# A change to a kernel

A Trainium2 kernel in Tile for eight cores. Each change is traced through the code before it is run; then its result is given, and at the end why.

## The inputs

From the reference program:

~~~python
kernel_name = 'mk_seq_postln_d1_jaxref_r8_4fed11'
~~~

The reference program's inputs, by name, type and shape, before any split over the cores:

~~~text
L0_attn_x: bfloat16 [4, 512, 256]
L0_attn_W_in: bfloat16 [256, 512]
L0_attn_conv_w: bfloat16 [256, 256, 4]
L0_attn_conv_b: bfloat16 [256]
L0_attn_W_x: bfloat16 [256, 160]
L0_attn_W_dt: bfloat16 [128, 256]
L0_attn_b_dt: bfloat16 [256]
L0_attn_A_log: bfloat16 [256, 16]
L0_attn_D: bfloat16 [256]
L0_attn_W_out: bfloat16 [256, 256]
L0_ffn_w_router: bfloat16 [256]
L0_ffn_wq: bfloat16 [256, 2048]
L0_ffn_bq: bfloat16 [2048]
L0_ffn_wk: bfloat16 [256, 1024]
L0_ffn_bk: bfloat16 [1024]
L0_ffn_wv: bfloat16 [256, 1024]
L0_ffn_bv: bfloat16 [1024]
L0_ffn_wo: bfloat16 [2048, 256]
L0_ffn_w_gate: bfloat16 [256, 1024]
L0_ffn_w_up: bfloat16 [256, 1024]
L0_ffn_w_down: bfloat16 [1024, 256]
L0_ffn_ln1_w: bfloat16 [256]
L0_ffn_ln2_w: bfloat16 [256]
~~~

## The kernel

This version passes the check below.

~~~python
import math
import numpy as np
import concourse.bass as bass
from concourse import mybir
from concourse.libnrt import PhysicalAddress, get_dma_mask_from_physical, logical_to_physical_core_id
F32, F16, BF, U32 = mybir.dt.float32, mybir.dt.float16, mybir.dt.bfloat16, mybir.dt.uint32
A = mybir.AluOpType
AF = mybir.ActivationFunctionType
X = mybir.AxisListType.X
EIGHT = ("core_a", "core_b", "hbm")
def input_shard_spec():
    return {
        "L0_attn_x": (("core_a", "core_b"), None, None),
        "L0_attn_W_dt": (None, "hbm"),
        "L0_attn_b_dt": ("hbm",),
        "L0_attn_A_log": ("hbm", None),
        "L0_attn_D": ("hbm",),
        "L0_ffn_wq": (None, EIGHT),
        "L0_ffn_bq": (EIGHT,),
        "L0_ffn_wk": (None, EIGHT),
        "L0_ffn_bk": (EIGHT,),
        "L0_ffn_wv": (None, EIGHT),
        "L0_ffn_bv": (EIGHT,),
    }
C_I, C_Z, C_IOTA, C_IOTB, C_TCOL, C_BAT, C_I2 = 0, 128, 376, 440, 504, 508, 516
C_END = 580
CH = [(0, 128), (128, 256), (384, 128)]
def _const16():
    p = np.arange(128)
    c = np.zeros((128, C_END), np.float32)
    c[:, C_I:C_I + 128] = np.eye(128)
    c[p, C_Z + 120 + p // 16] = 1.0
    c[:, C_IOTA:C_IOTA + 64] = np.arange(64)[None, :]
    c[:, C_IOTB:C_IOTB + 64] = 511 - 2 * np.arange(64)[None, :]
    c[:, C_TCOL:C_TCOL + 4] = p[:, None] + 128 * np.arange(4)[None, :]
    c[:, C_I2:C_I2 + 64] = (p[:, None] % 64 == np.arange(64)[None, :])
    c[:, C_BAT:C_BAT + 8] = 512 * (np.arange(8) // 2)[None, :]
    return c.astype(np.float16)
def _trig():
    inv = 1.0 / 10000.0 ** (np.arange(0, 128, 2, dtype=np.float32) / np.float32(128))
    ang = np.arange(512, dtype=np.float32)[:, None] * inv.astype(np.float32)
    return np.concatenate([np.cos(ang), np.cos(ang), np.sin(ang), np.sin(ang)], -1).astype(np.float16)
def kernel(tc, ins, outs):
    nc = tc.nc
    ve, sc, pe, gp, sp = nc.vector, nc.scalar, nc.tensor, nc.gpsimd, nc.sync
    out = outs[0][:, :, :].flatten_outer_dims()
    W = {k: ins[k][tuple(slice(None) for _ in ins[k].shape)] for k in ins}
    cst_d = nc.inline_tensor(_const16(), name="cst16")
    eye_d = nc.inline_tensor(np.eye(128, dtype=np.float32), name="eye32")
    trig_d = nc.inline_tensor(_trig(), name="trig16")
    ENG = mybir.EngineType
    with (
        tc.sbuf_pool(name="w", bufs=1) as wp,
        tc.sbuf_pool(name="t", bufs=2) as tp,
        tc.psum_pool(name="ps", bufs=1) as pp,
    ):
        def psum(tag, bufs):
            return pp.tile([128, 512], F32, tag=tag, bufs=bufs, name=f"ps_{tag}")
        def psA():
            return psum("A", 2)
        def psB():
            return psum("B", 4)
        def psO():
            return psum("O", 1)
        def T(shape, dt, name):
            return wp.tile(list(shape), dt, name=name)
        yall0 = T([128, 8, CH[0][1]], F16, "yall0")
        yp = {c: T([128, CH[c][1]], F16, f"yp{c}") for c in (1, 2)}
        ball = [T([128, 8, 128 if n_ == 128 else 256], BF, f"ball{c}") for c, (_, n_) in enumerate(CH)]
        xg = T([128, 8, 130], F16, "xg")
        aall = T([128, 8, 64], BF, "aall")
        fall = T([128, 2, 256], BF, "fall")
        xn = T([128, 4, 256], BF, "xn")
        cw = T([128, 2, 1024], BF, "cw")
        cst = T([128, C_END], F16, "cst")
        win = T([128, 2, 512], BF, "win")
        wx = T([128, 2, 160], BF, "wx")
        wdt = T([128, 128], BF, "wdt")
        wout = T([128, 2, 256], BF, "wout")
        rowsL = T([32, 128], BF, "rowsL")
        alog = T([128, 2, 16], BF, "alog")
        cbr = T([128, 256], BF, "cbr")
        bvr = T([128, 128], BF, "bvr")
        dbc = T([128, 128], BF, "dbc")
        I32 = T([128, 128], F32, "I32")
        wrb = T([128, 256], BF, "wrb")
        zz = T([128, 256], F16, "zz")
        ve.memset(zz[:], 0.0)
        bdr2 = T([128, 2, 2, 64], BF, "bdr2")
        ve.memset(cbr[:], 0.0)
        ve.memset(bdr2[:], 0.0)
        ve.memset(bvr[:], 0.0)
        onesr = T([128, 256], F16, "onesr")
        ve.memset(onesr[:], 1.0)
        ve.memset(rowsL[:], 0.0)
        cwv = W["L0_attn_conv_w"].rearrange("(h o) i k -> h o (i k)", h=2)
        xv = W["L0_attn_x"][0].rearrange("(i p) c -> p i c", p=128)
        winv = W["L0_attn_W_in"].rearrange("(h p) c -> p h c", p=128)
        sp.dma_start(out=cst[:, 0:C_I + 128], in_=cst_d[:, 0:C_I + 128])
        sc.dma_start(out=xn[:, 0, :], in_=xv[:, 0, :])
        sc.dma_start(out=cw[:, 0, :], in_=cwv[0])
        sp.dma_start(out=win[:, :, 0:256], in_=winv[:, :, 0:256])
        sp.dma_start(out=cw[:, 1, :], in_=cwv[1])
        sc.preload_act_table_set("natural_log_exp_and_others")
        for j in range(2):
            gp.dma_start(out=alog[64 * j:64 * j + 64], in_=W["L0_attn_A_log"].rearrange("(s p) n -> p s n", p=64))
        gp.dma_start(out=cbr[0:1, :], in_=W["L0_attn_conv_b"][None, :])
        gp.dma_start(out=bdr2[0:1], in_=W["L0_attn_b_dt"].rearrange("(z c) -> z c", z=2)[None, :, None, :].to_broadcast([1, 2, 2, 64]))
        sp.dma_start(out=xn[:, 1:3, :], in_=xv[:, 1:3, :])
        sp.dma_start(out=cst[:, C_I + 128:], in_=cst_d[:, C_I + 128:])
        sp.dma_start(out=wx[:], in_=W["L0_attn_W_x"].rearrange("(h p) c -> p h c", p=128))
        sp.dma_start(out=wdt[:], in_=W["L0_attn_W_dt"][:, :])
        sp.dma_start(out=dbc[:], in_=W["L0_attn_D"][None, :].to_broadcast([128, 128]))
        sp.dma_start(out=xn[:, 3, :], in_=xv[:, 3, :])
        sp.dma_start(out=win[:, :, 256:512], in_=winv[:, :, 256:512])
        sp.dma_start(out=wout[:], in_=W["L0_attn_W_out"].rearrange("(h p) c -> p h c", p=128))
        sp.dma_start(out=I32[:], in_=eye_d[:])
        sp.dma_start(out=wrb[:], in_=W["L0_ffn_w_router"][None, :].to_broadcast([128, 256]))
        row_src = [("L0_ffn_bq", 2), ("L0_ffn_bk", 1), ("L0_ffn_ln1_w", 2), ("L0_ffn_ln2_w", 2), ("L0_ffn_w_router", 2)]
        r0 = {}
        n = 0
        for name, k in row_src:
            r0[name] = n
            sp.dma_start(out=rowsL[n:n + k, :], in_=W[name].rearrange("(k c) -> k c", c=128))
            n += k
        sp.dma_start(out=bvr[0:1, :], in_=W["L0_ffn_bv"][None, :])
        G = T([128, 4, 512], F16, "G")
        sp.dma_start(out=G[:, :, 256:512], in_=trig_d.rearrange("(i p) c -> p i c", p=128))
        wqk = T([128, 2, 3, 128], BF, "wqk")
        wv_ = T([128, 2, 128], BF, "wv_")
        wo = T([128, 16, 256], BF, "wo")
        wg = T([128, 2, 1024], BF, "wg")
        wu = T([128, 2, 1024], BF, "wu")
        wd = T([128, 8, 256], BF, "wd")
        sp.dma_start(out=wqk[:, :, 0:2, :], in_=W["L0_ffn_wq"].rearrange("(h p) (a c) -> p h a c", p=128, a=2))
        sp.dma_start(out=wqk[:, :, 2, :], in_=W["L0_ffn_wk"].rearrange("(h p) c -> p h c", p=128))
        sp.dma_start(out=wv_[:], in_=W["L0_ffn_wv"].rearrange("(h p) c -> p h c", p=128))
        sp.dma_start(out=wo[:], in_=W["L0_ffn_wo"].rearrange("(j p) c -> p j c", p=128))
        sp.dma_start(out=wg[:], in_=W["L0_ffn_w_gate"].rearrange("(h p) c -> p h c", p=128))
        sp.dma_start(out=wu[:], in_=W["L0_ffn_w_up"].rearrange("(h p) c -> p h c", p=128))
        sp.dma_start(out=wd[:], in_=W["L0_ffn_w_down"].rearrange("(j p) c -> p j c", p=128))
        I16 = cst[:, C_I:C_I + 128]
        pid_v = ve.partition_id()
        half_v = ve.snap(pid_v % 2)
        pid_p = pe.partition_id()
        half_p = pe.snap(pid_p % 2)
        oth_p = pe.snap(1 - pid_p % 2)
        bat_p = pe.snap((pid_p // 2) * 2)
        pid_g = gp.partition_id()
        half_g = gp.snap(pid_g % 2)
        def const(v, name):
            t = T([128, 1], F32, name)
            gp.memset(t[:], v)
            return t
        eps5 = const(1e-5, "eps5")
        eps6 = const(1e-6, "eps6")
        epsr = const(1e-11, "epsr")
        epsb = const(2.5e-11, "epsb")
        ones16 = T([128, 128], F16, "ones16")
        gp.memset(ones16[:], 1.0)
        for c in (1, 2):
            gp.memset(yp[c][:], 0.0)
        gp.memset(fall[:], 0.0)
        cT = T([128, 2, 4, 256], F16, "cT")
        cwr = cw[:].rearrange("p h (i k) -> p h i k", k=4)
        E16 = T([128, 2048], F16, "E16")
        EA = T([128, 2048], BF, "EA")
        a32 = T([128, 2, 16], F32, "a32")
        ah = T([128, 2, 16], BF, "ah")
        D2 = T([128, 2, 512], F16, "D2")
        wdt2 = T([128, 2, 2, 64], BF, "wdt2")
        xs = T([128, 2, 512], F16, "xs")
        wxB = T([128, 2, 2, 128], F16, "wxB")
        diagD = T([128, 128], F16, "diagD")
        xT = T([128, 2, 512], BF, "xT")
        xcp = T([128, 2, 516], F16, "xcp")
        gp.memset(xcp[:, :, 0:3], 0.0)
        u = T([128, 2, 512], F16, "u")
        BC = T([128, 2, 512], F16, "BC")
        du = T([128, 512], F16, "du")
        sr = T([128, 512], F16, "sr")
        dAr = {k: [T([128, k, 512 // k + 2], F32, f"dA{k}_{j}") for j in range(4)] for k in (2, 4)}
        bur = {k: [T([128, k, 512 // k + 2], F16, f"bu{k}_{j}") for j in range(4)] for k in (2, 4)}
        HH = [T([128, 16, n_ + 2], F16, f"HH{c}") for c, (_, n_) in enumerate(CH)]
        st = T([128, 4, 6], F32, "st")
        mv = T([128, 4, 2], F32, "mv")
        ow = T([128, 4], F32, "ow")
        lv = T([128, 3, 4], F32, "lv")
        dl = T([128, 2, 4], F32, "dl")
        sg = T([128, 4], F32, "sg")
        nbg = T([128, 4], F32, "nbg")
        rstd = T([128, 4], F32, "rstd")
        rc = T([128, 2, 4], F32, "rc")
        junk = T([128, 4, 256], F32, "junk")
        score = T([128, 4], F32, "score")
        wrf = T([128, 256], F32, "wrf")
        sw = T([128, 1], F32, "sw")
        PX = T([128, 4, 32], F16, "PX")
        vecs = T([128, 32], F32, "vecs")
        vrot = T([128, 32], F32, "vrot")
        wrot = T([128, 2, 3, 128], BF, "wrot")
        rrot = T([32, 128], BF, "rrot")
        wrc = T([128, 2], F16, "wrc")
        iot = T([128, 2, 32], F16, "iot")
        iot4 = T([128, 4, 32], F16, "iot4")
        cnt = T([128, 4, 2], F32, "cnt")
        scale = 1.0 / math.sqrt(128.0)
        scr = T([128, 4], F16, "scr")
        tcol = T([128, 4], F16, "tcol")
        def vec(name, k=0):
            j = r0[name] + k
            return vecs[:, j:j + 1]
        def v2(ap, n):
            return ap[:, 0:2 * n].rearrange("p (h t) -> p h t", h=2)
        def evict(eng, dst, src):
            if eng is sc:
                sc.activation(dst, src, AF.Copy)
            else:
                ve.tensor_copy(dst, src)
        def warm(k, n):
            ps = psB()
            for _ in range(k):
                pe.matmul(ps[:, 0:n], zz[:, 0:128], zz[:, 0:n], start=True, stop=True)
        def conv_weights(oh):
            for ih in range(2):
                ps = psB()
                for k in range(4):
                    pe.matmul(ps[:, k * 128:(k + 1) * 128], cwr[:, oh, ih * 128:(ih + 1) * 128, k], I16, start=True, stop=True)
                evict(sc if ih == 0 else ve, cT[:, ih, :, oh * 128:(oh + 1) * 128], ps[:].rearrange("p (k o) -> p k o", k=4))
        def f1(c, eng, bank=psA):
            t0, n = CH[c]
            ps = bank()
            for h in range(2):
                for i in range(n // 128):
                    pe.matmul(ps[:, h * n + i * 128:h * n + (i + 1) * 128], xn[:, t0 // 128 + i, h * 128:(h + 1) * 128], I16, start=True, stop=True)
            evict(eng, xT[:, :, t0:t0 + n], v2(ps, n))
        def f2(c, bank=psA):
            t0, n = CH[c]
            ps = bank()
            for o in range(2):
                for h in range(2):
                    pe.matmul(ps[:, o * n:(o + 1) * n], win[:, h, o * 128:(o + 1) * 128], xT[:, h, t0:t0 + n], start=(h == 0), stop=(h == 1))
            return lambda eng: evict(eng, xcp[:, :, 3 + t0:3 + t0 + n], v2(ps, n))
        def conv_mms(c, ps):
            t0, n = CH[c]
            for o in range(2):
                first = True
                for h in range(2):
                    for k in range(4):
                        pe.matmul(ps[:, o * n:(o + 1) * n], cT[:, h, k, o * 128:(o + 1) * 128], xcp[:, h, t0 + k:t0 + k + n], start=first, stop=False)
                        first = False
                        yield
                pe.matmul(ps[:, o * n:(o + 1) * n], cbr[:, o * 128:(o + 1) * 128], onesr[:, 0:n], start=False, stop=True)
                yield
        def run(gen, k=99):
            for _ in range(k):
                if next(gen, 1):
                    return
        def silu_a(ps, w, tag):
            e = tp.tile([128, w], F32, tag=tag, name=tag)
            sc.activation(e[:], ps[:, 0:w], AF.Exp, scale=-1.0)
            sc.activation(e[:], e[:], AF.Ln, bias=1.0)
            sc.activation(e[:], e[:], AF.Exp, scale=-1.0)
            return e
        def f3u(c, ps, e):
            t0, n = CH[c]
            ve.tensor_tensor(u[:, :, t0:t0 + n], v2(ps, n), v2(e, n), A.mult)
            return lambda: sc.activation(xs[:, :, t0:t0 + n], v2(ps, n), AF.Copy)
        def f4(c, eng):
            t0, n = CH[c]
            sl = slice(t0, t0 + n)
            ps = psA()
            pb = (psB if c == 0 else psA)()[:, 0:2 * n]
            for h in range(2):
                pe.matmul(ps[:, 0:n], wx[:, h, 0:128], u[:, h, sl], start=(h == 0), stop=(h == 1))
            dt = tp.tile([128, 256], F16, tag="dt", name="dt")
            evict(eng, dt[:, 0:n], ps[:, 0:n])
            def bc_mm():
                for z in range(2):
                    for h in range(2):
                        pe.matmul(pb[:, z * n:(z + 1) * n], wxB[:, h, z, :], u[:, h, sl], start=(h == 0), stop=(h == 1))
            def wdt_mm():
                for z in range(2):
                    o = ps[:, z * n:(z + 1) * n]
                    pe.matmul(o, wdt2[:, z].rearrange("p j c -> p (j c)"), dt[:, 0:n], start=True, stop=False)
                    pe.matmul(o, bdr2[:, z].rearrange("p j c -> p (j c)"), onesr[:, 0:n], start=False, stop=True)
            p = tp.tile([128, 512], F32, tag="p", name="p")
            def softplus():
                sp_exp()
                sp_ln()
            def sp_exp():
                sc.activation(p[:, 0:2 * n], ps[:, 0:2 * n], AF.Exp)
            def sp_ln():
                sc.activation(p[:, 0:2 * n], p[:, 0:2 * n], AF.Ln, bias=1.0)
            def bc():
                sc.activation(BC[:, :, sl], pb.rearrange("p (h t) -> p h t", h=2), AF.Copy)
            def fin():
                ve.scalar_tensor_tensor(D2[:, :, sl], v2(p, n), 20.0, v2(ps, n), A.min, A.max)
                for z in range(2):
                    q = slice(64 * z, 64 * z + 64)
                    ve.tensor_tensor(du[q, sl], D2[q, z, sl], u[q, bass.ds(half_v, 1), sl].rearrange("p a t -> p (a t)"), A.mult)
            return bc_mm, wdt_mm, (sp_exp, sp_ln) if c == 1 else softplus, bc, fin
        def gate(t0, n):
            sl = slice(t0, t0 + n)
            ps = psA()
            for h in range(2):
                pe.matmul(ps[:, 0:n], win[:, h, bass.ds(half_p * 128 + 256, 128)], xT[:, h, sl], start=(h == 0), stop=(h == 1))
            e = silu_a(ps, n, f"eg{n}")
            return lambda: ve.tensor_tensor(sr[:, sl], ps[:, 0:n], e[:], A.mult)
        ybank = psum("Y", 1)
        units = []
        for c, (_, n_) in enumerate(CH):
            units += [(c, g, 512 // n_) for g in range(0, 16, 512 // n_)]
        first = {c: min(i for i, w in enumerate(units) if w[0] == c) for c in range(3)}
        pdu = {}
        dub_ = {}
        hcs = {}
        def ring(i):
            c, g0, k = units[i]
            return dAr[k][i % 4], bur[k][i % 4]
        def bcast(i):
            c, g0, k = units[i]
            t0, n = CH[c]
            sl = slice(t0, t0 + n)
            pd, pu = psB(), psB()
            pdu[i] = (pd, pu)
            for j in range(k):
                g = g0 + j
                pe.matmul(pd[:, j * n:(j + 1) * n], EA[:, g * 128:(g + 1) * 128], D2[:, g // 8, sl], start=True, stop=True)
            for j in range(k):
                g = g0 + j
                pe.matmul(pu[:, j * n:(j + 1) * n], E16[:, g * 128:(g + 1) * 128], du[:, sl], start=True, stop=True)
        on_pool = (3, 11)
        direct = (0, 1)
        def dub_act(i):
            pd, pu = pdu[i]
            if i in direct:
                dub_[i] = pu
            else:
                dub = tp.tile([128, 512], F16, tag="dub", bufs=4, name="dub")
                dub_[i] = dub
                sc.activation(dub[:], pu[:], AF.Copy)
        def da_act(i):
            c, g0, k = units[i]
            sc.activation(ring(i)[0][:, :, 2:], pdu[i][0][:].rearrange("p (j t) -> p j t", j=k), AF.Exp)
        def act(i):
            dub_act(i)
            da_act(i)
        def bu(i):
            c, g0, k = units[i]
            t0, n = CH[c]
            (gp if i in on_pool else ve).tensor_tensor(ring(i)[1][:, :, 2:], dub_[i][:].rearrange("p (j t) -> p j t", j=k),
                             BC[:, 0:1, t0:t0 + n].to_broadcast([128, k, n]), A.mult)
        def carry(i):
            c, g0, k = units[i]
            if c:
                gp.tensor_copy(ring(i)[1][:, :, 1], HH[c - 1][:, g0:g0 + k, CH[c - 1][1] + 1])
        def scan(i):
            c, g0, k = units[i]
            f = lambda ap: ap.rearrange("p j t -> p (j t)")
            dA, bu_ = ring(i)
            ve.tensor_tensor_scan(f(HH[c][:, g0:g0 + k, :]), f(dA[:]), f(bu_[:]), 0.0, A.mult, A.add)
        def hc(i, eng=None):
            c, g0, k = units[i]
            t0, n = CH[c]
            h = tp.tile([128, 512], F16, tag="hc", bufs=6, name="hc")
            hcs[i] = h
            (eng or gp).tensor_tensor(h[:].rearrange("p (j t) -> p j t", j=k), HH[c][:, g0:g0 + k, 2:],
                                      BC[:, 1:2, t0:t0 + n].to_broadcast([128, k, n]), A.mult)
        def nsum(i):
            c, g0, k = units[i]
            t0, n = CH[c]
            y = ybank[:, t0:t0 + n]
            if g0 == 0:
                pe.matmul(y, diagD[:], u[:, bass.ds(half_p, 1), t0:t0 + n].rearrange("p a t -> p (a t)"), start=True, stop=False)
            for j in range(k):
                g = g0 + j
                pe.matmul(y, cst[:, C_Z + 120 - 8 * g:C_Z + 248 - 8 * g], hcs[i][:, j * n:(j + 1) * n], start=False, stop=(g == 15))
        def fetch(i):
            bcast(i)
            act(i)
        def prep(i):
            bu(i)
            carry(i)
        def step(i, hc_eng=None, lag=4, ahead=2):
            if ahead and i + ahead < len(units):
                fetch(i + ahead)
                if i + ahead in on_pool:
                    prep(i + ahead)
            if i + 1 < len(units) and i + 1 not in on_pool:
                prep(i + 1)
            if i - lag >= 0:
                nsum(i - lag)
            scan(i)
            hc(i, hc_eng)
        def late_prep():
            ve.reduce_sum(sw[:], wrb[:], axis=X)
            gp.tensor_scalar(sw[:], sw[:], -1.0 / 256, None, A.mult)
            sc.activation(wrf[:], wrb[:], AF.Identity, bias=sw[:])
            gp.tensor_scalar(rrot[:, 0:64], rowsL[:, 64:128], -1.0, 1.0, A.mult, A.mult)
            gp.tensor_copy(rrot[:, 64:128], rowsL[:, 0:64])
            ps = psA()
            pe.matmul(ps[:, 0:32], rowsL[:], I16[0:32, 0:32], start=True, stop=True)
            pe.matmul(ps[:, 32:64], rrot[:], I16[0:32, 0:32], start=True, stop=True)
            sc.activation(vecs[:], ps[:, 0:32], AF.Copy)
            sc.activation(vrot[:], ps[:, 32:64], AF.Copy)
            j = r0["L0_ffn_bq"]
            gp.tensor_scalar(vecs[:, j:j + 2], vecs[:, j:j + 2], scale, None, A.mult)
            gp.tensor_scalar(vrot[:, j:j + 2], vrot[:, j:j + 2], scale, None, A.mult)
            gp.tensor_copy(wrc[:], vecs[:, r0["L0_ffn_w_router"]:r0["L0_ffn_w_router"] + 2])
            for z in range(2):
                gp.tensor_copy(iot[:, z, :], cst[:, bass.ds(half_g * 32 + (C_IOTB if z else C_IOTA), 32)])
            gp.tensor_tensor(tcol[:], cst[:, C_TCOL:C_TCOL + 4], cst[:, bass.ds(C_BAT + pid_g, 1)].to_broadcast([128, 4]), A.add)
            for t in range(4):
                gp.tensor_copy(iot4[:, t, :], iot[:, 0 if t in (0, 3) else 1, :])
        def late_prep2():
            sc.activation(wrot[:, :, :, 0:64], wqk[:, :, :, 64:128], AF.Copy, scale=-1.0)
            sc.activation(wrot[:, :, :, 64:128], wqk[:, :, :, 0:64], AF.Copy)
        shared = [yall0[:], yp[1][:], yp[2][:], ball[0][:], ball[1][:], ball[2][:], xg[:], aall[:], fall[:]]
        with tc.collective(replica_groups=[list(range(8))], sems=9, shared_outs=shared) as cc:
            S = cc.sems
            def p2p(body):
                for arm in tc.SwitchCoreId([ENG.Pool], n=256):
                    r = arm.logical % 8
                    par = arm.node_id_4 & 1
                    def send(dst, src, to, sem):
                        pd = logical_to_physical_core_id(arm.logical - r + to, par, trn_type="TRN2")
                        pa = PhysicalAddress.from_phys(pd)
                        cc.remote_dma(dst, src, remote_sem=sem, pid=pa.pnc, routing_id=pa.rid,
                                      dma_engine_mask=get_dma_mask_from_physical(arm.pa.phys, pd))
                    def inc(frm):
                        ps_ = logical_to_physical_core_id(arm.logical - r + frm, par, trn_type="TRN2")
                        return bin(get_dma_mask_from_physical(ps_, arm.pa.phys)).count("1")
                    body(r, send, inc)
            def make_yg(c):
                t0, n = CH[c]
                yg = T([128, n], F16, f"yg{c}")
                ve.tensor_tensor(yg[:], ybank[:, t0:t0 + n], sr[:, t0:t0 + n], A.mult)
                return yg
            def send_y0():
                yg = make_yg(0)
                i = cc.remote_dma_broadcast_einops(yall0[:], yg[:], remote_sem=S[0], repeat="R p f -> S p R f")
                cc.wait_inc(S[0], i, acquire=[yall0[:]])
            def swap_y(c):
                yg = make_yg(c)
                sem = {1: S[1], 2: S[5]}[c]
                def swap(r, send, inc):
                    send(yp[c][:], yg[:], r ^ 1, sem)
                    cc.wait_inc(sem, inc(r ^ 1), acquire=[yp[c][:]])
                p2p(swap)
                return yg
            pso = {}
            def post_pre(c):
                t0, n = CH[c]
                nt = n // 128
                tt = t0 // 128
                ps = psO() if c == 1 else psA()
                pso[c] = ps
                pe.matmul(ps[:, 0:nt * 256], I16, xn[:, tt:tt + nt, :].rearrange("p i f -> p (i f)"), start=True, stop=False)
                for i in range(nt):
                    o = ps[:, i * 256:(i + 1) * 256]
                    for h in range(2):
                        pe.matmul(o[:, h * 128:(h + 1) * 128], xs[:, h, t0 + i * 128:t0 + (i + 1) * 128], I16, start=False, stop=False)
            def post_y0():
                o = pso[0][:, 0:256]
                for h in range(2):
                    pe.matmul(o, yall0[:, bass.ds(bat_p + h, 1), :].rearrange("p a t -> p (a t)"), wout[:, h, :], start=False, stop=(h == 1))
            def post_y(c, y, which, last):
                nt = CH[c][1] // 128
                for i in range(nt):
                    pe.matmul(pso[c][:, i * 256:(i + 1) * 256], y[:, i * 128:(i + 1) * 128],
                              wout[:, bass.ds(which, 1), :].rearrange("p a f -> p (a f)"), start=False, stop=(last and i == nt - 1))
            def tiles(c):
                t0, n = CH[c]
                return [(t0 // 128 + i, pso[c][:, i * 256:(i + 1) * 256]) for i in range(n // 128)]
            def cols(c):
                t0, n = CH[c]
                return slice(t0 // 128, (t0 + n) // 128)
            def moments(c):
                for t, o in tiles(c):
                    ve.bn_stats(st[:, t, :], o)
                for t, o in tiles(c):
                    ve.bn_aggr(mv[:, t, :], st[:, t, :])
            def stats(cs_):
                cs = slice(cols(cs_[0]).start, cols(cs_[-1]).stop)
                sc.activation(lv[:, 0, cs], mv[:, cs, 1], AF.Ln, bias=eps5[:])
                sc.activation(rstd[:, cs], lv[:, 0, cs], AF.Exp, scale=-0.5)
                for c in cs_:
                    for t, o in tiles(c):
                        ve.tensor_tensor_reduce(out=junk[:, t], in0=o, in1=wrf[:], op0=A.mult, op1=A.add,
                                                accum_out=ow[:, t:t + 1], scale=1.0, scalar=0.0)
                ve.tensor_tensor(score[:, cs], ow[:, cs], rstd[:, cs], A.mult)
                sc.activation(lv[:, 1, cs], mv[:, cs, 1], AF.Ln, scale=1.0 + 1e-6, bias=epsr[:])
                sc.activation(sg[:, cs], lv[:, 1, cs], AF.Exp, scale=-0.5)
                ve.scalar_tensor_tensor(nbg[:, cs], mv[:, cs, 0], -1.0, sg[:, cs], A.mult, A.mult)
            def rows(c):
                for t, o in tiles(c):
                    sc.activation(G[:, t, 0:256], o, AF.Identity, scale=sg[:, t:t + 1], bias=nbg[:, t:t + 1])
            def row_factors():
                sc.activation(lv[:, 2, :], mv[:, :, 1], AF.Ln, scale=1.0 + 2.5e-6, bias=epsb[:])
                gp.tensor_tensor(dl[:, 0, :], lv[:, 0, :], lv[:, 1, :], A.subtract)
                gp.tensor_tensor(dl[:, 1, :], lv[:, 2, :], lv[:, 1, :], A.subtract)
                sc.activation(rc[:], dl[:], AF.Exp, scale=-0.5)
            def post_base(c):
                base = tp.tile([128, 2, 256], BF, tag="base", bufs=3, name="base")
                for i, (t, o) in enumerate(tiles(c)):
                    gp.tensor_scalar(base[:, i, :], G[:, t, 0:256], rc[:, 1, t:t + 1], 1.0, A.mult, A.mult)
                if CH[c][1] == 128:
                    mineb = tp.tile([128, 128], BF, tag="minebh", name="minebh")
                    gp.tensor_copy(mineb[:], base[:, 0, bass.ds(half_g * 128, 128)])
                else:
                    mineb = tp.tile([128, 256], BF, tag="mineb", name="mineb")
                    gp.tensor_copy(mineb[:], base[:, bass.ds(half_g, 1), :].rearrange("p a f -> p (a f)"))
                t0, n = CH[c]
                i = cc.remote_dma_broadcast_einops(ball[c][:], mineb[:], remote_sem=S[2 + c], repeat="R p f -> S p R f")
                cc.wait_inc(S[2 + c], i, acquire=[ball[c][:]])
            def store_base(c, after):
                def dma(o, i):
                    d = sp.dma_start(out=o, in_=i)
                    tc.add_manual_dep(d.ins, after.ins.name, mybir.DependencyInfo(mybir.DependencyClass.Sync, mybir.DependencyReason.DATA),
                                      reason="the stores start behind the exchange")
                t0, n = CH[c]
                ov = out.rearrange("(b t) f -> t b f", b=4)
                if n == 128:
                    dma(ov[t0:t0 + 128], ball[c][:].rearrange("p (b h) f -> p b (h f)", b=4))
                else:
                    for h in range(2):
                        dma(ov[t0 + h * 128:t0 + (h + 1) * 128], ball[c][:].rearrange("p (b h) f -> p h b f", b=4)[:, h])
            jk = T([128, 512], BF, "jk")
            jk2 = T([128, 512], BF, "jk2")
            P = T([128, 4, 32], F16, "P")
            rk = T([128, 4], F32, "rk")
            gp.memset(cnt[:], 0.0)
            def spread(bank, t):
                pe.matmul(bank[:, t * 128:(t + 1) * 128], score[:, t:t + 1].to_broadcast([128, 128]), I32[:], start=True, stop=True)
            def count(t, a, b, z):
                if t in (0, 3):
                    ve.tensor_scalar(jk[:, a:b], (psSa if a < 384 else psSc)[:, a:b], score[:, t:t + 1], 0.0, A.is_gt, A.add, accum_out=cnt[:, t, z:z + 1])
                else:
                    sc.activation(jk2[:, a:b], (psSb if a < 384 else psSd)[:, a:b], AF.Sign, scale=-1.0, bias=score[:, t:t + 1], accum_out=cnt[:, t, z:z + 1])
            fin = T([32, 256], BF, "fin")
            idx = T([128, 2], U32, "idx")
            def tail():
                psG, psT, psX = psB(), psB(), psA()
                for k in (2, 3, 0, 1):
                    for t in range(4):
                        dst = psG[:, k * 32:(k + 1) * 32] if k < 2 else psT[:, (k - 2) * 32:(k - 1) * 32]
                        pe.matmul(dst, G[:, t, k * 128:(k + 1) * 128], P[:, t, :], start=(t == 0), stop=(t == 3))
                for t in range(4):
                    pe.matmul(psT[0:32, 64:65], P[:, t, :], tcol[:, t:t + 1], start=(t == 0), stop=(t == 3))
                pay = T([128, 130], F16, "pay")
                gp.memset(pay[:, 128:130], 0.0)
                for h in range(2):
                    ve.tensor_scalar(pay[:, 32 * h:32 * h + 32], psG[:, 32 * h:32 * h + 32], vec("L0_ffn_ln1_w", h), None, A.mult)
                sc.activation(pay[:, 64:128], psT[:, 0:64], AF.Copy)
                sc.activation(pay[0:32, 128:129], psT[0:32, 64:65], AF.Copy)
                i = cc.remote_dma_broadcast_einops(xg[:], pay[:], remote_sem=S[6], repeat="R p f -> S p R f")
                cc.wait_inc(S[6], i, acquire=[xg[:]])
                row_factors()
                post_base(0)
                ve.tensor_tensor(PX[:], P[:], rc[:, 0, :, None].to_broadcast([128, 4, 32]), A.mult)
                warm(5, 256)
                for h in range(2):
                    for t in range(4):
                        pe.matmul(psX[:, h * 32:(h + 1) * 32], G[:, t, h * 128:(h + 1) * 128], PX[:, t, :], start=(t == 0), stop=(t == 3))
                xo = T([128, 2, 32], F16, "xo")
                ve.tensor_copy(xo[:].rearrange("p h t -> p (h t)"), psX[:, 0:64])
                gcol = T([128, 2], F32, "gcol")
                gc16 = T([128, 2], F16, "gc16")
                for q in range(4):
                    gp.tensor_copy(gcol[32 * q:32 * q + 32, :], xg[0:32, bass.ds(q, 2, step=4), 128])
                gp.tensor_copy(gc16[:], gcol[:])
                hT = [xg[:, :, 32 * h:32 * h + 32] for h in range(2)]
                cos = xg[:, :, 64:96]
                sin = xg[:, :, 96:128]
                cs2 = xg[:, :, 64:128].rearrange("p r (z s) -> p z r s", z=2)
                v3 = lambda ap: ap.rearrange("p (r s) -> p r s", r=8)
                v32 = lambda ap: ap.rearrange("p z (r s) -> p z r s", r=8)
                rope = T([128, 3, 256], F16, "rope")
                t1 = T([128, 3, 2, 256], F16, "t1")
                qb = T([128, 2, 2, 256], F16, "qb")
                hcc = T([128, 2, 256], F16, "hcc")
                mask = T([128, 2, 128], F16, "mask")
                gp.tensor_copy(hcc[:].rearrange("p h (r s) -> p h r s", r=8), xg[:, :, 0:64].rearrange("p r (h s) -> p h r s", h=2))
                proj = {}
                psm = psA()
                for a in (2, 0, 1):
                    ps = psB()
                    proj[a] = ps
                    for z, w in ((0, wqk), (1, wrot)):
                        for h in range(2):
                            pe.matmul(v3(ps[:, z * 256:(z + 1) * 256]), w[:, h, a, :], hT[h], start=(h == 0), stop=(h == 1))
                    if a == 0:
                        for j in range(2):
                            pe.matmul(psm[:, j * 128:(j + 1) * 128], gc16[:, j:j + 1].to_broadcast([128, 128]), I16, start=True, stop=True)
                    j = r0["L0_ffn_bq"] + a
                    if a < 2:
                        for z, b in ((0, vecs), (1, vrot)):
                            sc.activation(qb[:, a, z, :], ps[:, z * 256:(z + 1) * 256], AF.Identity, scale=scale, bias=b[:, j:j + 1])
                psv = psB()
                vt = T([128, 2, 128], BF, "vt")
                for i in range(2):
                    for h in range(2):
                        pe.matmul(psv[:, i * 128:(i + 1) * 128], hcc[:, h, i * 128:(i + 1) * 128], wv_[:, h, :], start=(h == 0), stop=False)
                    pe.matmul(psv[:, i * 128:(i + 1) * 128], onesr[:, 0:128], bvr[:], start=False, stop=True)
                sc.activation(vt[:].rearrange("p i f -> p (i f)"), psv[:, 0:256], AF.Copy)
                jk_ = r0["L0_ffn_bk"]
                ve.scalar_tensor_tensor(v3(t1[:, 2, 0, :]), v3(proj[2][:, 0:256]), vecs[:, jk_:jk_ + 1], cos, A.add, A.mult)
                ve.scalar_tensor_tensor(v3(t1[:, 2, 1, :]), v3(proj[2][:, 256:512]), vrot[:, jk_:jk_ + 1], sin, A.add, A.mult)
                ve.tensor_tensor(rope[:, 2, :], t1[:, 2, 0, :], t1[:, 2, 1, :], A.add)
                for a in range(2):
                    ve.tensor_tensor(v32(t1[:, a]), v32(qb[:, a]), cs2, A.mult)
                    if a == 0:
                        for j in range(2):
                            ve.tensor_scalar(mask[:, j, :], psm[:, j * 128:(j + 1) * 128], gcol[:, j:j + 1], -60000.0, A.is_gt, A.mult)
                gp.tensor_copy(idx[:], gcol[:])
                for c in (1, 2):
                    post_base(c)
                nmx = T([128, 4], BF, "nmx")
                pT = T([128, 2, 384], BF, "pT")
                attn = T([128, 8, 2, 32], BF, "attn")
                rs = T([128, 2, 256], F32, "rs")
                k_ = lambda i: rope[:, 2, i * 128:(i + 1) * 128]
                def qk(a):
                    ps = psB()
                    for z in range(2):
                        pe.matmul(ps[:, 0:128], t1[:, a, z, 0:128], k_(0), start=(z == 0), stop=False)
                    pe.matmul(ps[:, 0:128], I16, mask[:, 0, :], start=False, stop=True)
                    for z in range(2):
                        pe.matmul(ps[:, 128:384], t1[:, a, z, 128:256], rope[:, 2, :], start=(z == 0), stop=False)
                    pe.matmul(ps[:, 256:384], I16, mask[:, 1, :], start=False, stop=True)
                    ve.tensor_tensor(rope[:, a, :], t1[:, a, 0, :], t1[:, a, 1, :], A.add)
                    for i, (o, n_) in enumerate(((0, 128), (128, 256))):
                        ve.reduce_max(nmx[:, 2 * a + i:2 * a + i + 1], ps[:, o:o + n_], axis=X, negate=True)
                def kq(a):
                    ps = psB()
                    pe.matmul(ps[:, 0:256], k_(0), rope[:, a, :], start=True, stop=False)
                    pe.matmul(ps[:, 0:128], mask[:, 0, :], I16, start=False, stop=False)
                    pe.matmul(ps[:, 256:384], k_(1), rope[:, a, 128:256], start=False, stop=False)
                    pe.matmul(ps[:, 256:384], mask[:, 1, :], I16, start=False, stop=False)
                    return ps
                def soft(a, ps):
                    for o, qq in ((0, 0), (128, 1), (256, 1)):
                        pe.matmul(ps[:, o:o + 128], nmx[:, 2 * a + qq:2 * a + qq + 1].to_broadcast([128, 128]), I16, start=False, stop=(o == 256))
                    sc.activation(pT[:, a, :], ps[:, 0:384], AF.Exp)
                qk(0)
                qk(1)
                kq0 = kq(0)
                soft(0, kq0)
                kq1 = kq(1)
                soft(1, kq1)
                pv, pss = {}, {}
                for a in range(2):
                    pss[a] = psA()
                    for lhs0, lhs1, ps in ((ones16[:], ones16[:], pss[a]), (vt[:, 0, :], vt[:, 1, :], None)):
                        if ps is None:
                            ps = pv[a] = psB()
                        pe.matmul(ps[:, 0:256], lhs0, pT[:, a, 0:256], start=True, stop=False)
                        pe.matmul(ps[:, 128:256], lhs1, pT[:, a, 256:384], start=False, stop=True)
                    sc.activation(rs[:, a, :], pss[a][:, 0:256], AF.Ln)
                    sc.activation(rs[:, a, :], rs[:, a, :], AF.Exp, scale=-1.0)
                    ve.tensor_tensor(attn[:, :, a, :], pv[a][:, 0:256].rearrange("p (s t) -> p s t", s=8),
                                     rs[:, a, :].rearrange("p (s t) -> p s t", s=8), A.mult)
                i = cc.remote_dma_broadcast_einops(aall[:], attn[:].rearrange("p s a t -> p s (a t)"), remote_sem=S[7], rearrange="R p S f -> S p R f")
                cc.wait_inc(S[7], i, acquire=[aall[:]])
                warm(3, 256)
                psg = psA()
                for h in range(2):
                    pe.matmul(psg[0:32, 256:257], xo[:, h, :], wrc[:, h:h + 1], start=(h == 0), stop=(h == 1))
                for h in range(2):
                    pe.matmul(psg[0:32, h * 128:(h + 1) * 128], xo[:, h, :], I16, start=True, stop=True)
                gc = T([32, 2], F32, "gc")
                sc.activation(gc[:, 0:1], psg[0:32, 256:257], AF.Exp, scale=-1.0)
                sc.activation(gc[:, 0:1], gc[:, 0:1], AF.Ln, bias=1.0)
                sc.activation(gc[:, 0:1], gc[:, 0:1], AF.Exp, scale=-1.0)
                warm(9, 256)
                av = aall[:].rearrange("p r (a t) -> p (r a) t", a=2)
                psx = psB()
                for h in range(2):
                    pe.matmul(psx[:, h * 32:(h + 1) * 32], I16, xo[:, h, :], start=True, stop=False)
                    for j in range(16):
                        pe.matmul(psx[:, h * 32:(h + 1) * 32], wo[:, j, h * 128:(h + 1) * 128], av[:, j, :], start=False, stop=(j == 15))
                x1 = T([128, 64], F16, "x1")
                sq2 = T([128, 64], F16, "sq2")
                sq_ = sc.activation(sq2[:], psx[:, 0:64], AF.Square)
                ve.tensor_copy(x1[:], psx[:, 0:64])
                ps = psA()
                warm(3, 256)
                for h in range(2):
                    pe.matmul(ps[:, 0:32], ones16[:], sq2[:, h * 32:(h + 1) * 32], start=(h == 0), stop=(h == 1))
                warm(5, 256)
                r2 = T([128, 32], F32, "r2")
                sc.activation(r2[:], ps[:, 0:32], AF.Ln, scale=1.0 / 256, bias=eps6[:])
                sc.activation(r2[:], r2[:], AF.Exp, scale=-0.5)
                for c in range(3):
                    store_base(c, sq_)
                xw = T([128, 2, 32], F32, "xw")
                for h in range(2):
                    ve.tensor_scalar(xw[:, h, :], x1[:, h * 32:(h + 1) * 32], vec("L0_ffn_ln2_w", h), None, A.mult)
                h2 = T([128, 2, 32], BF, "h2")
                ve.tensor_tensor(h2[:], xw[:], r2[:, None, :].to_broadcast([128, 2, 32]), A.mult)
                ve.tensor_scalar(gc[:, 1:2], gc[:, 0:1], -1.0, 2.0, A.mult, A.add)
                v0 = T([32, 256], F32, "v0")
                ve.tensor_scalar(v0[:], psg[0:32, 0:256], gc[:, 1:2], None, A.mult)
                pg, pu = psB(), psB()
                for w, ps in ((wg, pg), (wu, pu)):
                    for j in range(8):
                        for h in range(2):
                            pe.matmul(ps[:, j * 32:(j + 1) * 32], w[:, h, j * 128:(j + 1) * 128], h2[:, h, :], start=(h == 0), stop=(h == 1))
                psF = psO()
                Fv = psF[0:32, 0:256]
                for h in range(2):
                    pe.matmul(psF[0:32, h * 128:(h + 1) * 128], x1[:, h * 32:(h + 1) * 32], I16, start=(h == 0), stop=False)
                eg = T([128, 256], F32, "eg")
                sc.activation(eg[:], pg[:, 0:256], AF.Exp, scale=-1.0)
                sc.activation(eg[:], eg[:], AF.Ln, bias=1.0)
                sc.activation(eg[:], eg[:], AF.Exp, scale=-1.0)
                gs = T([128, 256], F32, "gs")
                ve.tensor_copy(gs[:], pg[:, 0:256])
                ag = T([128, 256], F32, "ag")
                ve.tensor_tensor(ag[:], pu[:, 0:256], gs[:], A.mult)
                warm(9, 256)
                actm = T([128, 8, 32], BF, "actm")
                ve.tensor_tensor(actm[:].rearrange("p j t -> p (j t)"), ag[:], eg[:], A.mult)
                for j in range(8):
                    pe.matmul(Fv, actm[:, j, :], wd[:, j, :], start=False, stop=(j == 7))
                vv = T([32, 256], F32, "vv")
                ve.scalar_tensor_tensor(vv[:], Fv, gc[:, 0:1], v0[:], A.mult, A.add)
                fs = T([32, 6], F32, "fs")
                fm = T([32, 2], F32, "fm")
                ve.bn_stats(fs[:], vv[:])
                ve.bn_aggr(fm[:], fs[:])
                fr = T([32, 1], F32, "fr")
                sc.activation(fr[:], fm[:, 1:2], AF.Ln, bias=eps5[0:32, :])
                sc.activation(fr[:], fr[:], AF.Exp, scale=-0.5)
                ve.tensor_scalar(fin[:], vv[:], fm[:, 0:1], fr[:], A.subtract, A.mult)
            def selectors(eng, k, what):
                i3 = I16[:, k * 32:(k + 1) * 32, None].to_broadcast([128, 32, 16])
                for w in what:
                    if w == 2:
                        eng.tensor_copy(E16[:, k * 512:(k + 1) * 512].rearrange("p (a b) -> p a b", b=16), i3)
                    else:
                        i2 = cst[:, C_I2 + (k % 2) * 32:C_I2 + (k % 2) * 32 + 32, None].to_broadcast([128, 32, 16])
                        eng.tensor_tensor(EA[:, k * 512:(k + 1) * 512].rearrange("p (a b) -> p a b", b=16), i2,
                                          ah[:, k // 2:k // 2 + 1, :].to_broadcast([128, 32, 16]), A.mult)
            gp.tensor_copy(scr[:, 1:2], zz[:, bass.ds(half_g, 1)])
            for k in (4, 2):
                for j in range(4):
                    gp.memset(dAr[k][j][:, :, 0:2], 0.0)
                    gp.memset(bur[k][j][:, :, 0:2], 0.0)
            with tc.manual_schedule(engines={ENG.PE, ENG.DVE, ENG.Activation}):
                warm(10, 256)
                psw = psB()
                pe.matmul(psw[:, 0:1], zz[:, 0:128], zz[:, bass.ds(half_p, 1)], start=True, stop=True)
                warm(3, 256)
                ve.tensor_copy(scr[:, 0:1], zz[:, bass.ds(half_v, 1)])
                sc.activation(a32[:], alog[:], AF.Exp)
                f1(0, ve)
                conv_weights(0)
                x0c = f2(0)
                x0c(ve)
                warm(2, 256)
                conv_weights(1)
                f1(1, sc, psB)
                ps0 = psA()
                cv0 = conv_mms(0, ps0)
                run(cv0, 9)
                for j in range(2):
                    ve.tensor_copy(wdt2[:, :, j, :], wdt[:].rearrange("p (z c) -> p z c", z=2))
                ve.tensor_scalar(a32[:], a32[:], 1e30, -1.0, A.min, A.mult)
                ve.tensor_copy(ah[:], a32[:])
                ve.tensor_tensor(ah[64:128], a32[64:128], ah[64:128], A.subtract)
                selectors(gp, 0, (2,))
                for h in range(2):
                    gp.tensor_copy(wxB[:, h].rearrange("p z (a b) -> p z a b", b=16),
                                   wx[:, h, 128:160].rearrange("p (z b) -> p z b", z=2)[:, :, None, :].to_broadcast([128, 2, 8, 16]))
                selectors(gp, 1, (2, 0))
                gp.tensor_tensor(diagD[:], I16, dbc[:], A.mult)
                selectors(gp, 2, (2, 0))
                selectors(gp, 3, (2, 0))
                run(cv0)
                x1c = f2(1, psB)
                e0 = silu_a(ps0, 256, "e256")
                x1c(ve)
                f3u(0, ps0, e0)()
                ps1 = psO()
                cv1 = conv_mms(1, ps1)
                run(cv1, 2)
                bm0, wdt0, sp0, bc0, fin0 = f4(0, ve)
                selectors(ve, 0, (0,))
                run(cv1, 4)
                wdt0()
                sp0()
                bm0()
                bc0()
                fin0()
                run(cv1)
                e1 = tp.tile([128, 512], F32, tag="e512", name="e512")
                sc.activation(e1[:], ps1[:], AF.Exp, scale=-1.0)
                fetch(0)
                bu(0)
                sc.activation(e1[:], e1[:], AF.Ln, bias=1.0)
                sc.activation(e1[:], e1[:], AF.Exp, scale=-1.0)
                fetch(1)
                scan(0)
                hc(0)
                fetch(2)
                x1s = f3u(1, ps1, e1)
                bu(1)
                bu(2)
                bm1, wdt1, sp1, bc1, fin1 = f4(1, sc)
                bm1()
                bc1()
                scan(1)
                hc(1)
                wdt1()
                sp1[0]()
                bcast(3)
                dub_act(3)
                sp1[1]()
                da_act(3)
                x1s()
                scan(2)
                hc(2)
                bu(3)
                fin1()
                scan(3)
                hc(3)
                fetch(4)
                prep(4)
            with tc.manual_schedule(engines={ENG.PE}):
                f1(2, sc)
                fetch(5)
                x2c = f2(2)
                x2c(sc)
                step(4)
                ps2 = psA()
                run(conv_mms(2, ps2))
                e2 = silu_a(ps2, 256, "e256")
                x2s = f3u(2, ps2, e2)
                step(5)
                x2s()
                step(6)
                bm2, wd2, sp2, bc2, fin2 = f4(2, sc)
                bm2()
                step(7)
                wd2()
                sp2()
                bc2()
                fin2()
                step(8)
                g0 = gate(0, 384)
                step(9)
                g0()
                step(10)
                g1 = gate(384, 128)
                send_y0()
                g1()
                step(11, ve)
                fetch(14)
                prep(13)
                scan(12)
                hc(12)
                nsum(8)
                nsum(9)
                fetch(15)
                prep(14)
                scan(13)
                hc(13)
                nsum(10)
                nsum(11)
                yg1 = swap_y(1)
                post_pre(0)
                post_y0()
                nsum(12)
                late_prep()
                late_prep2()
                post_pre(1)
                post_pre(2)
                post_y(1, yg1, half_p, False)
            with tc.manual_schedule(engines={ENG.PE, ENG.DVE, ENG.Activation, ENG.Pool}):
                prep(15)
                scan(14)
                hc(14)
                nsum(13)
                scan(15)
                hc(15, ve)
                moments(0)
                nsum(14)
                nsum(15)
                yg2 = swap_y(2)
                post_y(2, yg2, half_p, False)
                stats((0,))
                post_y(1, yp[1], oth_p, True)
                moments(1)
                rows(0)
                warm(2, 256)
                post_y(2, yp[2], oth_p, True)
                moments(2)
                psSa, psSb, psSc, psSd = psB(), psB(), psB(), psB()
                spread(psSa, 0)
                spread(psSb, 0)
                warm(4, 256)
                stats((1, 2))
                for t in (1, 2):
                    spread(psSa, t)
                for t in (1, 2):
                    spread(psSb, t)
                rows(1)
                spread(psSc, 3)
                spread(psSd, 3)
                count(0, 0, 384, 0)
                count(1, 0, 384, 0)
                count(2, 0, 384, 0)
                count(3, 0, 384, 0)
                count(3, 384, 512, 1)
                count(0, 384, 512, 1)
                warm(8, 256)
                count(1, 384, 512, 1)
                count(2, 384, 512, 1)
                rows(2)
                ve.tensor_tensor(rk[:], cnt[:, :, 0], cnt[:, :, 1], A.add)
                ve.tensor_tensor(P[:], iot4[:], rk[:, :, None].to_broadcast([128, 4, 32]), A.is_equal)
                tail()
            def collect(r, send, inc):
                q = 32 * (r % 4)
                send(fall[q:q + 32, r // 4, :], fin[:], 0, S[8])
                if r == 0:
                    cc.wait_inc(S[8], sum(inc(k) for k in range(8)), acquire=[fall[:]])
            p2p(collect)
        scat = [gp.indirect_dma_start(out[:, :], bass.IndirectOffsetOnAxis(ap=idx[:, j:j + 1], axis=0), fall[:, j, :], None) for j in range(2)]
        tc.declare_no_dep(scat[1].ins, scat[0].ins, reason="the two scatters write different rows")
~~~

## The check

Each version is built for the chip and then run in the instruction-level simulator with its race detector on. The run must end, and the outputs must be finite and agree with the reference within bounds. A version can fail by a data race, a semaphore race, a deadlock, NaN or inf, wrong values, a read of memory that it has not written, or a refusal by the build. The simulator fills memory that was never written with NaN and refuses most reads of bytes that still belong to an earlier tile. Tile gives a tile its slot at its first write; tiles of one tag take their slots in the order in which the code first writes them, while other ready work may be reordered; a deadlock over slots is found when the kernel is built.

## Change 1, to the kernel above

~~~diff
--- before.py
+++ after.py
@@ -179,8 +179,8 @@
         BC = T([128, 2, 512], F16, "BC")
         du = T([128, 512], F16, "du")
         sr = T([128, 512], F16, "sr")
-        dAr = {k: [T([128, k, 512 // k + 2], F32, f"dA{k}_{j}") for j in range(4)] for k in (2, 4)}
-        bur = {k: [T([128, k, 512 // k + 2], F16, f"bu{k}_{j}") for j in range(4)] for k in (2, 4)}
+        dAr = {k: [T([128, k, 512 // k + 2], F32, f"dA{k}_{j}") for j in range(3)] for k in (2, 4)}
+        bur = {k: [T([128, k, 512 // k + 2], F16, f"bu{k}_{j}") for j in range(3)] for k in (2, 4)}
         HH = [T([128, 16, n_ + 2], F16, f"HH{c}") for c, (_, n_) in enumerate(CH)]
         st = T([128, 4, 6], F32, "st")
         mv = T([128, 4, 2], F32, "mv")
@@ -317,7 +317,7 @@
         hcs = {}
         def ring(i):
             c, g0, k = units[i]
-            return dAr[k][i % 4], bur[k][i % 4]
+            return dAr[k][i % 3], bur[k][i % 3]
         def bcast(i):
             c, g0, k = units[i]
             t0, n = CH[c]
@@ -330,7 +330,7 @@
             for j in range(k):
                 g = g0 + j
                 pe.matmul(pu[:, j * n:(j + 1) * n], E16[:, g * 128:(g + 1) * 128], du[:, sl], start=True, stop=True)
-        on_pool = (3, 11)
+        on_pool = (11,)
         direct = (0, 1)
         def dub_act(i):
             pd, pu = pdu[i]
@@ -399,7 +399,7 @@
             sc.activation(wrf[:], wrb[:], AF.Identity, bias=sw[:])
             gp.tensor_scalar(rrot[:, 0:64], rowsL[:, 64:128], -1.0, 1.0, A.mult, A.mult)
             gp.tensor_copy(rrot[:, 64:128], rowsL[:, 0:64])
-            ps = psA()
+            ps = psB()
             pe.matmul(ps[:, 0:32], rowsL[:], I16[0:32, 0:32], start=True, stop=True)
             pe.matmul(ps[:, 32:64], rrot[:], I16[0:32, 0:32], start=True, stop=True)
             sc.activation(vecs[:], ps[:, 0:32], AF.Copy)
@@ -745,7 +745,7 @@
                                           ah[:, k // 2:k // 2 + 1, :].to_broadcast([128, 32, 16]), A.mult)
             gp.tensor_copy(scr[:, 1:2], zz[:, bass.ds(half_g, 1)])
             for k in (4, 2):
-                for j in range(4):
+                for j in range(3):
                     gp.memset(dAr[k][j][:, :, 0:2], 0.0)
                     gp.memset(bur[k][j][:, :, 0:2], 0.0)
             with tc.manual_schedule(engines={ENG.PE, ENG.DVE, ENG.Activation}):
@@ -873,8 +873,6 @@
                 post_pre(0)
                 post_y0()
                 nsum(12)
-                late_prep()
-                late_prep2()
                 post_pre(1)
                 post_pre(2)
                 post_y(1, yg1, half_p, False)
@@ -882,6 +880,8 @@
                 prep(15)
                 scan(14)
                 hc(14)
+                late_prep()
+                late_prep2()
                 nsum(13)
                 scan(15)
                 hc(15, ve)
~~~

### Trace

1. Hunks in order.
   - `dAr` and `bur` go from four to three buffers for each k in (2, 4).
   - `ring(i)` indexes with `i % 3`.
   - `on_pool` loses unit 3, so `bu(3)` moves to `ve`.
   - `late_prep` takes its bank from tag B (4 slots) instead of A (2).
   - The memset loop covers `range(3)`.
   - `late_prep()` and `late_prep2()` move from the PE-only manual block, after `nsum(12)`, into the last manual block, after `hc(14)`.

2. Unit table: `CH` has n = 128, 256, 128, so units 0-3 have k=4, units 4-11 have k=2, and units 12-15 have k=4. Ring slots by i%3: 0,1,2,0 for units 0-3; 1,2,0,1,2,0,1,2 for 4-11; 0,1,2,0 for 12-15. Does any writer of a slot stand in the code before the scan of the previous occupant?

3. First trips: unit 3 reuses slot 0. `da_act(3)` stands after `scan(0)` and `scan(1)`, and `bu(3)` stands after `scan(2)`. Both follow `scan(0)`, the only reader of slot 0. `fetch(4)` goes to the k=2 set, which is fresh.

4. Middle: `step(i)` runs `fetch(i+2)`, then `prep(i+1)`, then `scan(i)`. The fetch writes slot (i+2)%3, which equals (i-1)%3, and `scan(i-1)` was traced in the previous step. At `step(5)`, `fetch(7)` writes slot 1, last read by `scan(4)`. At `step(9)`, `fetch(11)` and the early `prep(11)` write slot 2, last read by `scan(8)`. Three slots are exactly enough.

5. End: `fetch(12)`, `fetch(13)`, `fetch(14)` take k=4 slots 0,1,2, long after scans 0-3. `fetch(15)` writes slot 0 and stands after `scan(12)`; `prep(15)` comes later still. No value is overwritten before its scan in code order, and Tile tracks these write-after-read edges.

6. Pad columns: `gp.memset(dAr[k][j][:, :, 0:2], 0.0)` for j in 0..2 covers every remaining buffer. Unit 3 has c=0, so no carry, and its column 1 must still be zero. In the k=4 set, `carry` first runs for unit 12, after `scan(3)`. Good.

7. Does `bu(3)` on DVE make a cycle? It needs `dub_act(3)` on ACT, which follows `sp1[0]()` and `bcast(3)`. `bcast(3)` needs two B slots; the two of unit 1 are freed by `da_act(1)` and by the direct-reading `bu(1)`, which stands before `scan(1)` on DVE. `sp1[0]` needs `wdt1` and the ACT eviction of `dt`. `da_act(3)` now also waits on `scan(0)`, earlier on DVE. Nothing in this chain waits on a DVE instruction behind `bu(3)`. `fin1()` comes after it and needs only `sp1`. Unit 3 is absent from `direct`, so its input is an SBUF `dub`, legal for VectorE. No `step` call reaches i+ahead = 3.

8. Tag `dub` (4) and tag `hc` (6): `dub` of unit 15 can take the slot freed by `bu(11)`, issued by Pool at step 9. `hc(15)` needs `nsum(9)`, traced before `fetch(15)`. Neither order changed.

9. `late_prep` on tag B: four banks precede it, pd and pu of units 14 and 15. Unit 14's are released by `da_act(14)` and `dub_act(14)`, which need only earlier work. Its own bank is released by the copies into `vecs` and `vrot`. The following B tiles are the warm tile, `psSa`, `psSb`, a warm tile, `psSc`, `psSd`; if one had to await `psSa`, `count(0, 0, 384, 0)` and `count(3, 0, 384, 0)` read only `psSa` and precede any DVE use of `psSc`. No cycle.

10. Tag A loses one tile between `post_pre(0)` and `post_pre(2)`. `psX` in `tail` needs one of those two, whose last reads, `rows(0)` and `rows(2)`, precede it.

11. Moved block in manual order on four engines. DVE `reduce_sum(sw)` follows `scan(14)`; Pool scales `sw`, makes `rrot`; ACT makes `wrf`; PE runs two matmuls; ACT copies; Pool scales `vecs`. Pool's `carry(15)` and `hc(14)` stand ahead of it and need only `scan(14)` or older. PE then continues with `nsum(13)`. `scan(15)` needs `carry(15)`, already ahead. Every edge points backward in the text, so the four queues advance.

12. Is any result read before its moved writer? `wrf` is first read in `stats((0,))`, `iot4` at the `P` compare, and `vecs`, `vrot`, `wrot`, `wrc`, `tcol` inside `tail()`. All follow the new place. No remote wait gates it except `swap_y(1)`, whose send precedes its wait on every core.

13. `bu(11)` on GpSimd reads `dub`, `BC` and writes SBUF, so the Trainium skill's bar on GpSimd in PSUM is kept.

14. Weighing: no fault was met. The riskiest new access is `da_act(3)` and `bu(3)` overwriting slot 0, closed by `scan(0)` standing before `bcast(3)`; the next is the B bank in `late_prep`, closed by the ACT reads of unit 14. The forecast is a pass.

Verdict before the run: it passes the check (chance of passing: 88 in 100).

### Result

The version passed the check.

## Why change 1 passed

A near version deadlocked:

~~~text
concourse.bass_interp.DeadlockException: Deadlock detected!
Tile ps_A_1357 (needed by I-1358, InstMatmult from kernel.py::403) is waiting for a slot of tag 'A' of pool 'ps' (bufs=2); all of that tag's slots are held by ps_A_1321, ps_A_1338.
If the tiles on a line above must be live at the same time, raise bufs= for their tag or give some of them another tag.
Core 0, ins I-1359, InstMatmult from kernel.py::404 deadlocked waiting for instruction I-1358, InstMatmult from kernel.py::403 to start in instruction I-1359
Core 0, ins I-1360, InstActivation from kernel.py::405 deadlocked waiting for instruction I-1358, InstMatmult from kernel.py::403 to complete in instruction I-1360
[cut]
~~~

From that version to this one:

~~~diff
--- before.py
+++ after.py
@@ -400,5 +400,5 @@
             gp.tensor_scalar(rrot[:, 0:64], rowsL[:, 64:128], -1.0, 1.0, A.mult, A.mult)
             gp.tensor_copy(rrot[:, 64:128], rowsL[:, 0:64])
-            ps = psA()
+            ps = psB()
             pe.matmul(ps[:, 0:32], rowsL[:], I16[0:32, 0:32], start=True, stop=True)
             pe.matmul(ps[:, 32:64], rrot[:], I16[0:32, 0:32], start=True, stop=True)
~~~

The tightest place is the bank of `late_prep` after its move behind `post_pre(1)` and `post_pre(2)`. Tag A has two slots. `post_pre` takes A for chunks 0 and 2 (chunk 1 uses `psO()`), and those tiles stay live through `stats` and `rows`. In the near version `late_prep` still said `ps = psA()`. Its first matmul, `pe.matmul(ps[:, 0:32], rowsL[:], ...)`, therefore waited for a third A slot; the message says "all of that tag's slots are held by ps_A_1321, ps_A_1338", which are the tiles of chunks 0 and 2, the last two A tiles written before it. Their last reads, `rows(0)` and `rows(2)`, stand later in the manual order. They also stand behind `sc.activation(vecs[:], ps[:, 0:32], AF.Copy)` on Activation, which the message shows waiting too (I-1360, from line 405).

With `ps = psB()` the tile takes one of four B slots. The preceding four B tiles are pd and pu of units 14 and 15, and their reads by `act(14)` and `act(15)` come earlier, so a slot frees. In the kernel before the change, `late_prep()` stood before `post_pre(2)`, which let its A tile free first.

The three-slot ring holds because `fetch(i + ahead)` writes slot (i-1)%3 after `scan(i-1)` stands in the code.

The trace in hindsight. The forecast was right. Step 9 decided it: the B slot is released by earlier Activation reads. Step 10 saw the A tiles of `post_pre(0)` and `post_pre(2)` but did not say that they fill both slots, which is why A would have deadlocked.

Step 7 is right that two slots come free for `bcast(3)`: B has four slots, and the tiles before unit 3 are those of units 1 and 2, because `f4(1, sc)` takes A.

Step 12 is false in "No remote wait gates it except `swap_y(1)`". `cc.wait_inc` holds no engine by itself; later accesses of the buffers in `acquire=` wait. The wait of `swap_y(1)` covers `yp[1]`, which is first read by `post_y(1, yp[1], oth_p, True)`, behind `late_prep` on PE. In the code, a remote count that stands ahead of the matmuls of `late_prep`, in the manual block before, is that of `send_y0()`, for which `post_y0()` waits when it reads `yall0`. In the code `post_y0()` stood ahead of `late_prep()` before the change too, so the forecast is not touched.

The result settles the doubts of steps 7, 9 and 11 about cycles; the run on a chip is not run.

To carry over. When a helper that takes a PSUM tile is moved in a manual schedule, count the live tiles of its tag at the new place; where they fill every slot, check that the last read of at least one holder stands earlier than the helper in the manual order.
